# A change to a kernel

A Trainium2 kernel in raw Bass. Each change is traced through the code before it is run; then its result is given, and at the end why.

## The inputs

From the reference program:

~~~python
kernel_name = 'mk_perceiver_d1_seqx_r4_5c07e9'
~~~

The reference program's inputs, by name, type and shape:

~~~text
x: float32 [16, 64, 256]
ctx_1024: float32 [16, 256, 256]
L0_xattn_Wq: float32 [256, 256]
L0_xattn_Wk: float32 [256, 256]
L0_xattn_Wv: float32 [256, 256]
L0_attn_Wq: float32 [256, 256]
L0_attn_Wk: float32 [256, 256]
L0_attn_Wv: float32 [256, 256]
L0_attn_g_scale: float32 []
L0_ffn_gate_w: float32 [8, 256]
L0_ffn_lb_bias: float32 [8]
L0_ffn_expert_gate_w: float32 [8, 128, 256]
L0_ffn_expert_up_w: float32 [8, 128, 256]
L0_ffn_expert_down_w: float32 [8, 256, 128]
L0_ffn_shared_gate_w: float32 [256, 256]
L0_ffn_shared_up_w: float32 [256, 256]
L0_ffn_shared_down_w: float32 [256, 256]
~~~

## The kernel

This version passes the check below. Parts that the changes do not touch are left out, as marked.

~~~python
from contextlib import ExitStack
import concourse.bass as bass
from concourse import mybir
ALU = mybir.AluOpType
ACT = mybir.ActivationFunctionType
AX = mybir.AxisListType
F32 = mybir.dt.float32
F32R = mybir.dt.float32r
F16 = mybir.dt.float16
P = 128
D = 256
KC = D // P
BATCH = 16
SEQ = 64
CTX = 256
TOK = BATCH * SEQ
TILES = TOK // P
GB = P // SEQ
GK = GB * CTX
XH = 4
XD = D // XH
XP = XH // 2
SH = 16
SD = D // SH
SP_ = SH // 2
NE = 8
CH = 128
SHARED = 2
CHUNKS = SHARED + NE
# ... lines 30 to 39 left out
def build(nc, x, ctx_t, w_cross, w_self, g_scale, gate_w, lb_bias, w_ffn, ident32, ident16, rank, out):
    with ExitStack() as ctx:
# ... lines 42 to 45 left out
        id32 = sb("id32", [P, P])
# ... lines 47 to 56 left out
        gate_hl = [sb(f"gate_{n}", [P, KC, P], F32R) for n in ("hi", "lo")]
        xs = sb("xs", [P, TILES, D])
        wx_raw = sb("wx_raw", [P, 3, KC, D])
        wx = [sb(f"wx_{n}", [P, 3, KC, D], F32R) for n in ("hi", "lo")]
        ws_raw = sb("ws_raw", [P, KC, 3 * D])
        ws = [sb(f"ws_{n}", [P, KC, 3 * D], F32R) for n in ("hi", "lo")]
# ... lines 63 to 67 left out
        xn2 = sb("xn2", [P, D])
        xn3 = sb("xn3", [P, D])
        lnt = [sb(f"lnt_{n}", [P, KC, TOK], F32R) for n in ("hi", "lo")]
        ln2t = [sb(f"ln2t_{n}", [P, KC, P], F32R) for n in ("hi", "lo")]
        ctx_raw = [sb(f"ctx_raw{n}", [P, KC, GK]) for n in range(2)]
        cx = [sb(f"cx_{n}", [P, 2, KC, GK], F32R) for n in ("hi", "lo")]
        qbd = [sb(f"qbd_{n}", [P, XP, BATCH, P], F32R) for n in ("hi", "lo")]
        kt = [sb(f"kt_{n}", [P, XP, GK], F32R) for n in ("hi", "lo")]
        vx = [sb(f"vx_{n}", [P, 2, GK // P, XH, XD + 1], F16) for n in ("hi", "lo")]
        negmax = sb("negmax", [P, TILES, GB, XP])
        p32 = sb("p32", [P, GB, XP, CTX])
        ph = [sb(f"p_{n}", [P, GB, XP, CTX], F16) for n in ("hi", "lo")]
# ... lines 80 to 82 left out
        raw = sb("raw", [P, 2 * D])
        sq = sb("sq", [P, 2 * D])
# ... lines 85 to 89 left out
        rnorm = sb("rnorm", [P, 2, 2 * SH])
        unit = sb("unit", [P, 2, SH, SD])
        stack = [sb(f"stack_{n}", [P, SH, 4, SD], F16) for n in ("q", "k")]
        qt = sb("qt", [P, SP_, P], F16)
        kbd = sb("kbd", [P, SP_, GB, 2, SEQ], F16)
        vbd = [sb(f"vbd_{n}", [P, 3, GB, SP_, 2, SD + 1], F16) for n in ("hi", "lo")]
        s32 = sb("s32", [P, GB, SP_, SEQ])
        sh = [sb(f"s_{n}", [P, GB, SP_, SEQ], F16) for n in ("hi", "lo")]
        rsum2 = sb("rsum2", [P, TILES, SH])
        att2 = sb("att2", [P, D])
        et = sb("et", [NE, TOK])
        S = sb("S", [P, TILES, NE])
# ... lines 102 to 115 left out
        wf_own = [sb(f"wf_{n}", [P, 2, WC], F32R) for n in ("hi", "lo")]
# ... lines 117 to 122 left out
        ps = ctx.enter_context(nc.psum_tensor("ps", [P, 8, 512], F32))
        def bank(b):
            return ps[:, b, :]
# ... lines 126 to 136 left out
        ws_hi, ws_lo = sem("ws_hi"), sem("ws_lo")
        cx_hi, cx_lo = sem("cx_hi"), sem("cx_lo")
        wf_hi, wf_lo = sem("wf_hi"), sem("wf_lo")
        p_lo, s_lo, p_hi, s_hi = sem("p_lo"), sem("s_lo"), sem("p_hi"), sem("s_hi")
        newton_step, rnorm_ready = sem("newton_step"), sem("rnorm_ready")
# ... lines 142 to 145 left out
        ln2_turned, ln3_turned = sem("ln2_turned"), sem("ln3_turned")
        p_turned, pv_done, spv_done = sem("p_turned"), sem("pv_done"), sem("spv_done")
        qkv_done = sem("qkv_done")
        q_turned, k_turned = sem("q_turned"), sem("k_turned")
# ... lines 150 to 152 left out
        exp_done, sexp_done = sem("exp_done"), sem("sexp_done")
        ln2_hi, ln3_hi = sem("ln2_hi"), sem("ln3_hi")
        k_hi, v_hi, pt_ready = sem("k_hi"), sem("v_hi"), sem("pt_ready")
        raw_ready, sq_ready, sv_hi = sem("raw_ready"), sem("sq_ready"), sem("sv_hi")
        log_ready, guess_ready = sem("log_ready"), sem("guess_ready")
        kbd_ready, et_ready = sem("kbd_ready"), sem("et_ready")
# ... lines 159 to 162 left out
        xn1_ready, xn2_ready, xn3_ready = sem("xn1_ready"), sem("xn2_ready"), sem("xn3_ready")
        ln1_lo, q_lo = sem("ln1_lo"), sem("q_lo")
        negmax_ready = sem("negmax_ready")
        unit_ready, stack_hi, stack_ready = sem("unit_ready"), sem("stack_hi"), sem("stack_ready")
        ln2_lo, ln3_lo = sem("ln2_lo"), sem("ln3_lo")
        k_lo, v_lo, sv_lo = sem("k_lo"), sem("v_lo"), sem("sv_lo")
        ss_sum, ss_ready = sem("ss_sum"), sem("ss_ready")
        rsum_ready, att_ready, x_cross = sem("rsum_ready"), sem("att_ready"), sem("x_cross")
        rsum2_ready, att2_ready, x_self = sem("rsum2_ready"), sem("att2_ready"), sem("x_self")
        qt_ready = sem("qt_ready")
# ... lines 173 to 176 left out
        def tile_of(slot, lag):
            g = slot - lag
            return g if 0 <= g < TILES else None
        block = ctx.enter_context(nc.Block())
        @block.sync
        def _(sp):
# ... lines 183 to 190 left out
            for dst, src in ((id32[:, :], ident32), (id16[:, :], ident16), (rank_sb[:, :, :], rank),
                             (g_sb[:, :], g_scale), (bias_sb[:, :], lb_bias), (gate_raw[:, :, :], gate_w)):
                sp.dma_start(dst, src).then_inc(d_const, 16)
# ... lines 194 to 199 left out
            for c in range(CHUNKS):
# ... lines 201 to 205 left out
            for n in range(TILES // 2):
                sp.wait_ge(x_ffn, (CHUNKS - 1) * TILES + 2 * n + 2)
# ... lines 208 to 211 left out
        def _(pool):
            def split_hi(dst, src):
                return pool.tensor_scalar(dst, src, 1.0, 0.0, ALU.mult, ALU.add)
            def inverse_std(n, g0, g1, stats_done):
                pool.wait_ge(ln_stats[n], stats_done)
                pool.tensor_scalar(veps[n][:, g0:g1], meanvar[n][:, g0:g1, 1], 1.0, EPS_LN, ALU.mult, ALU.add
                                   ).then_inc(pool_veps, 1)
                count["veps"] += 1
                pool.wait_ge(pool_veps, count["veps"])
                pool.tensor_tensor(rstd[n][:, g0:g1], veps[n][:, g0:g1], minus_half[:, 0:g1 - g0], ALU.pow
                                   ).then_inc(rstd_ready[n], g1 - g0)
# ... lines 223 to 228 left out
            def context_lo(g):
                pool.wait_ge(cx_hi, g + 1)
                pool.tensor_tensor(cx[1][:, g % 2], ctx_raw[g % 2][:, :, :], cx[0][:, g % 2].bitcast(F32),
                                   ALU.subtract).then_inc(cx_lo, 1)
# ... lines 233 to 242 left out
            inverse_std(0, 0, TILES // 2, TILES // 2)
            inverse_std(0, TILES // 2, TILES, TILES)
# ... lines 245 to 250 left out
            pool.memset(kbd[:, :, :, :, :].bitcast(F32), 0.0).then_inc(zeroed, 1)
            for n in range(2):
                pool.memset(vbd[n][:, :, :, :, :, :], 0.0).then_inc(zeroed, 1)
            pool.wait_ge(zeroed, 8)
            for j in range(2):
                rows = slice(j * SEQ, (j + 1) * SEQ)
                pool.memset(vbd[0][rows, :, :, :, j, SD:], 1.0).then_inc(zeroed, 1)
                pool.wait_ge(zeroed, 9 + j)
            pool.wait_ge(d_ws, 16)
            split_hi(ws[0][:, :, :], ws_raw[:, :, :]).then_inc(ws_hi, 1)
            for i in range(SLOTS):
                g = tile_of(i, 1)
                if g is not None:
                    for b in range(GB):
# ... lines 265 to 267 left out
                        pool.tensor_tensor(ph[1][:, b], p32[:, b], ph[0][:, b], ALU.subtract).then_inc(p_lo, 1)
                g = tile_of(i, 4)
                if g is not None:
                    for b in range(GB):
                        pool.wait_ge(s_hi, GB * g + b + 1)
                        if g >= 1:
                            pool.wait_ge(spv_done, g)
                        pool.tensor_tensor(sh[1][:, b], s32[:, b], sh[0][:, b], ALU.subtract).then_inc(s_lo, 1)
# ... lines 276 to 279 left out
                if g is not None:
                    pool.wait_ge(ss_ready, g + 1)
                    if g >= 2:
                        pool.wait_ge(unit_ready, g - 1)
                    pool.wait_ge(guess_ready, g + 1)
                    pool.tensor_tensor(newton[:, :], guess[:, :], guess[:, :], ALU.mult).then_inc(newton_step, 1)
                    pool.wait_ge(newton_step, 3 * g + 1)
                    pool.tensor_tensor(newton[:, :], newton[:, :], ssm[:, :], ALU.mult).then_inc(newton_step, 1)
                    pool.wait_ge(newton_step, 3 * g + 2)
                    pool.tensor_scalar(newton[:, :], newton[:, :], -0.5, 1.5, ALU.mult, ALU.add
                                       ).then_inc(newton_step, 1)
# ... lines 291 to 302 stand in the diff
                chunk_hi(c)
        @block.scalar
        def _(act):
            def keys_hi(g):
                for m in range(XP):
                    act.wait_ge(k_done, XP * g + m + 1)
                    act.copy(kt[0][:, m, :], bank(m)).then_inc(k_hi, 1)
            def values_hi(g):
                for n in range(2):
                    act.wait_ge(v_done, (GK // P) * g + 2 * n + 2)
                    act.copy(vx[0][:, g % 2, 2 * n:2 * n + 2, :, 0:XD],
                             bank(3 - n).rearrange("p (t h d) -> p t h d", t=2, h=XH)).then_inc(v_hi, 1)
            act.preload_act_table_set("natural_log_exp_and_others")
            for n in (1, 2, 0):
                act.wait_ge(d_wx[n], 16)
                act.copy(wx[0][:, n], wx_raw[:, n]).then_inc(wx_hi, 1)
            keys_hi(0)
            values_hi(0)
            for n in range(TILES // 2):
                act.wait_ge(ln1_turned, 2 * (n + 1))
                act.copy(lnt[0][:, :, n * 2 * P:(n + 1) * 2 * P].rearrange("p c (t m) -> p t c m", t=2),
                         bank(4 + n).rearrange("p (t c m) -> p t c m", t=2, c=KC)).then_inc(ln1_hi, 1)
            act.wait_ge(zeroed, 1)
            act.wait_ge(const_ready, 3)
            for half in range(2):
                for m in range(XP):
                    act.wait_ge(q_done, 2 * half + m + 1)
                    src = bank(2 * half + m).rearrange("p (b q) -> p b q", q=SEQ)
                    for j in range(2):
                        rows = slice(j * XD, (j + 1) * XD)
                        act.activation(qbd[0][rows, m, half * 8:half * 8 + 8, j * SEQ:(j + 1) * SEQ], src[rows],
                                       ACT.Copy, scale=XSCALE).then_inc(q_hi, 1)
            for i in range(SLOTS):
                g = tile_of(i, 1)
                if g is not None:
                    for b in range(GB):
                        act.wait_ge(negmax_ready, GB * g + b + 1)
                        if g >= 1:
                            act.wait_ge(p_lo, GB * (g - 1) + b + 1)
                        for m in range(XP):
# ... lines 343 to 348 stand in the diff
                        act.wait_ge(ss_done, GB * g + b + 1)
                        if g >= 1:
# ... lines 351 to 389 stand in the diff
                    if g >= 1:
                        act.wait_ge(rnorm_ready, g)
                    act.activation(logs[:, :], ssm[:, :], ACT.Ln, scale=LOG_LIFT).then_inc(log_ready, 1)
# ... lines 393 to 408 stand in the diff
                               bias=bias_neg[:, 0:1], scale=-1.0).then_inc(et_ready, 1)
            act.wait_ge(p_lo, GB * TILES)
            act.wait_ge(s_done, GB * TILES)
            for c in range(CHUNKS):
                for n in range(2):
                    act.wait_ge(gate_done, 2 * c + n + 1)
                    if c >= 1:
                        act.wait_ge(h_ready, 2 * (c - 1) + n + 1)
                    act.activation(sg[:, n], bank(n), ACT.Silu).then_inc(sg_ready, 1)
                for n in range(2):
# ... lines 419 to 421 left out
                    act.copy(hh[0][:, c % 2, n * HALF:(n + 1) * HALF], h32[:, n]).then_inc(h_hi, 1)
        @block.vector
        def _(dve):
            count = {"stat": 0, "route": 0}
            def layernorm_stats(n, g):
                dve.bn_stats(stats[n][:, g, :], xs[:, g, :]).then_inc(stat_ready, 1)
                count["stat"] += 1
                dve.wait_ge(stat_ready, count["stat"])
                dve.bn_aggr(meanvar[n][:, g, :], stats[n][:, g, :]).then_inc(ln_stats[n], 1)
            def normalize(n, g, dst, ready):
                dve.wait_ge(rstd_ready[n], g + 1)
                dve.wait_ge(ln_stats[n], g + 1)
                dve.tensor_scalar(dst, xs[:, g, :], meanvar[n][:, g, 0:1], rstd[n][:, g:g + 1],
                                  ALU.subtract, ALU.mult).then_inc(ready, 1)
            def weights_lo(k, n):
                dve.wait_ge(wx_hi, k + 1)
                dve.tensor_tensor(wx[1][:, n], wx_raw[:, n], wx[0][:, n].bitcast(F32), ALU.subtract
                                  ).then_inc(wx_lo, 1)
            def keys_lo(g):
                for m in range(XP):
                    dve.wait_ge(k_hi, XP * g + m + 1)
                    dve.tensor_tensor(kt[1][:, m, :], bank(m), kt[0][:, m, :].bitcast(F32), ALU.subtract
                                      ).then_inc(k_lo, 1)
            def values_lo(g):
                for n in range(2):
                    dve.wait_ge(v_hi, 2 * g + n + 1)
                    view = (slice(None), g % 2, slice(2 * n, 2 * n + 2), slice(None), slice(0, XD))
                    dve.tensor_tensor(vx[1][view], bank(3 - n).rearrange("p (t h d) -> p t h d", t=2, h=XH),
                                      vx[0][view], ALU.subtract).then_inc(v_lo, 1)
            def context_lo(g):
                dve.wait_ge(cx_hi, g + 1)
                dve.tensor_tensor(cx[1][:, g % 2], ctx_raw[g % 2][:, :, :], cx[0][:, g % 2].bitcast(F32),
                                  ALU.subtract).then_inc(cx_lo, 1)
            def chunk_lo(c):
                dve.wait_ge(wf_hi, c + 1)
                if c >= WBUF:
                    dve.wait_ge(down_done, TILES * (c - WBUF + 1))
                dve.tensor_tensor(wf[1][c % WBUF], wf_raw[c % 2], wf[0][c % WBUF].bitcast(F32),
                                  ALU.subtract).then_inc(wf_lo, 1)
            def ln1_part(n):
                dve.wait_ge(ln1_hi, n + 1)
                cols = slice(n * 2 * P, (n + 1) * 2 * P)
                dve.tensor_tensor(lnt[1][:, :, cols].rearrange("p c (t m) -> p t c m", t=2),
                                  bank(4 + n).rearrange("p (t c m) -> p t c m", t=2, c=KC),
                                  lnt[0][:, :, cols].bitcast(F32).rearrange("p c (t m) -> p t c m", t=2),
                                  ALU.subtract).then_inc(ln1_lo, 1)
# ... lines 468 to 474 left out
            for g in range(TILES):
                dve.wait_ge(d_x[g // (TILES // 2)], 16)
                layernorm_stats(0, g)
            keys_lo(0)
            weights_lo(2, 0)
            for g in range(2):
                normalize(0, g, xn1[:, g, :], xn1_ready)
            values_lo(0)
            for g in range(2, TILES):
                dve.wait_ge(ln1_turned, g - 1)
                normalize(0, g, xn1[:, g % 2, :], xn1_ready)
# ... lines 486 to 489 left out
            dve.tensor_scalar(g_shift[:, :], g_sb[:, :], -1.0, None, ALU.mult).then_inc(const_ready, 1)
            dve.tensor_scalar(bias_neg[:, :], bias_sb[:, :], -1.0, None, ALU.mult).then_inc(const_ready, 1)
# ... lines 492 to 495 left out
            for half in range(2):
                for m in range(XP):
                    src = bank(2 * half + m).rearrange("p (b q) -> p b q", q=SEQ)
                    for j in range(2):
                        rows = slice(j * XD, (j + 1) * XD)
                        view = (rows, m, slice(half * 8, half * 8 + 8), slice(j * SEQ, (j + 1) * SEQ))
                        dve.wait_ge(q_hi, 4 * half + 2 * m + j + 1)
                        dve.scalar_tensor_tensor(out=qbd[1][view], in0=src[rows], scalar=XSCALE,
                                                 in1=qbd[0][view].bitcast(F32), op0=ALU.mult, op1=ALU.subtract
                                                 ).then_inc(q_lo, 1)
            dve.wait_ge(ws_hi, 1)
            dve.tensor_tensor(ws[1][:, :, :], ws_raw[:, :, :], ws[0][:, :, :].bitcast(F32), ALU.subtract
                              ).then_inc(ws_lo, 1)
# ... lines 509 to 511 left out
            dve.tensor_tensor(gate_hl[1][:, :, 0:NE], gate_raw[:, :, :], gate_hl[0][:, :, 0:NE].bitcast(F32),
                              ALU.subtract).then_inc(const_ready, 1)
            def add_attention(g, psum, heads, hd, rs, scaled, rs_ready, scaled_ready, x_done):
                dve.reciprocal(rs[:, g, :], psum[:, :, hd]).then_inc(rs_ready, 1)
                dve.wait_ge(rs_ready, g + 1)
                if g >= 1:
                    dve.wait_ge(x_done, g)
                dve.tensor_tensor(scaled[:, :].rearrange("p (h d) -> p h d", h=heads), psum[:, :, 0:hd],
                                  rs[:, g, :].unsqueeze(2).to_broadcast([P, heads, hd]), ALU.mult
                                  ).then_inc(scaled_ready, 1)
                dve.wait_ge(scaled_ready, g + 1)
                dve.tensor_tensor(xs[:, g, :], xs[:, g, :], scaled[:, :], ALU.add).then_inc(x_done, 1)
                dve.wait_ge(x_done, g + 1)
            for i in range(SLOTS):
                g = tile_of(i, 1)
                if g is not None:
                    for b in range(GB):
# ... lines 529 to 544 stand in the diff
                        dve.wait_ge(exp_done, GB * g + b + 1)
# ... lines 546 to 551 stand in the diff
                        dve.wait_ge(sexp_done, GB * g + b + 1)
                        if g >= 1:
                            dve.wait_ge(spv_done, g)
                        dve.tensor_copy(sh[0][:, b], s32[:, b]).then_inc(s_hi, 1)
# ... lines 556 to 600 stand in the diff
                    if g >= 1:
                        dve.wait_ge(ss_ready, g)
                    dve.tensor_reduce(ss[:, :], sq[:, :].rearrange("p (h d) -> p h d", d=SD), AX.X, ALU.add
                                      ).then_inc(ss_sum, 1)
                    dve.wait_ge(ss_sum, g + 1)
# ... lines 606 to 615 stand in the diff
                g = tile_of(i, 1)
                if g is not None:
                    dve.wait_ge(pv_done, g + 1)
                    add_attention(g, bank(2)[:, 0:XH * (XD + 1)].rearrange("p (h d) -> p h d", h=XH), XH, XD,
                                  rsum, att, rsum_ready, att_ready, x_cross)
                    layernorm_stats(1, g)
                if i in (SLOTS - 3, SLOTS - 2):
                    chunk_lo(i - (SLOTS - 3))
# ... lines 624 to 627 left out
            def over_experts(a):
                return a[:, :].unsqueeze(2).to_broadcast([P, TILES, NE])
            def over_tiles(a):
                return a[:, :].unsqueeze(1).to_broadcast([P, TILES, NE])
            def pick_first(src, best, hot):
                step(dve.tensor_reduce(best[:, :], src[:, :, :], AX.X, ALU.max))
                step(dve.tensor_tensor(r1[:, :, :], src[:, :, :], over_experts(best), ALU.is_equal))
                step(dve.tensor_tensor(r1[:, :, :], r1[:, :, :], rank_sb[:, :, :], ALU.mult))
                step(dve.tensor_reduce(pick[:, :], r1[:, :, :], AX.X, ALU.max))
                step(dve.tensor_tensor(hot[:, :, :], r1[:, :, :], over_experts(pick), ALU.is_equal))
            def gate_times_up(c):
                for n in range(2):
# ... lines 640 to 644 left out
                    dve.tensor_tensor(h32[:, n], sg[:, n], bank(2 + n), ALU.mult).then_inc(h_ready, 1)
                for n in range(2):
                    dve.wait_ge(h_hi, 2 * c + n + 1)
                    dve.tensor_tensor(hh[1][:, c % 2, n * HALF:(n + 1) * HALF], h32[:, n],
                                      hh[0][:, c % 2, n * HALF:(n + 1) * HALF].bitcast(F32), ALU.subtract
                                      ).then_inc(h_lo, 1)
            def add_chunk(c):
                for t in range(TILES):
# ... lines 653 to 655 left out
                    y = bank(4 + t // 2)[:, (t % 2) * D:(t % 2 + 1) * D]
                    if c < SHARED:
                        ins = dve.tensor_tensor(xs[:, t, :], y, xs[:, t, :], ALU.add)
                    else:
                        ins = dve.scalar_tensor_tensor(out=xs[:, t, :], in0=y,
                                                       scalar=coef[:, t, c - SHARED:c - SHARED + 1],
                                                       in1=xs[:, t, :], op0=ALU.mult, op1=ALU.add)
                    ins.then_inc(x_ffn, 1)
            dve.wait_ge(s_lo, GB * TILES)
# ... lines 665 to 670 left out
            step(dve.scalar_tensor_tensor(out=rest[:, :, :], in0=onehot[0][:, :, :], scalar=-2.0, in1=S[:, :, :],
                                          op0=ALU.mult, op1=ALU.add))
# ... lines 673 to 677 left out
            step(dve.tensor_tensor(r1[:, :, :], S[:, :, :], tally[:, :, 1, :], ALU.mult))
            dve.tensor_tensor(tally[:, :, 0, :], r1[:, :, :], over_experts(rden), ALU.mult).then_inc(tally_ready, 1)
            gate_times_up(1)
            dve.wait_ge(tally_done, 1)
            step(dve.tensor_reduce(total[:, :], bank(7)[:, 0:TILES * 2 * NE].rearrange("p (t e) -> p e t", t=TILES),
                                   AX.X, ALU.add))
            step(dve.tensor_scalar(cnt[:, :], total[:, NE:], 1.0, None, ALU.max))
            step(dve.reciprocal(rcnt[:, :], cnt[:, :]))
# ... lines 686 to 696 stand in the diff
                n = 0
                for c in range(k):
                    for a, b in PARTS:
                        mm = pe.matmul(dst, lhs(a, c), rhs(b, c), start=(n == 0), stop=(n == 3 * k - 1))
                        n += 1
                return mm
            pe.wait_ge(d_const, 16 * 6)
            def keys(g):
                pe.wait_ge(cx_lo, g + 1)
                for m in range(XP):
                    product(bank(m), lambda a, c: wx[a][:, 1, c, m * P:(m + 1) * P],
                            lambda b, c: cx[b][:, g % 2, c, :], KC).then_inc(k_done, 1)
            def values(t, g):
                product(bank(3 - t // 2)[:, (t % 2) * D:(t % 2 + 1) * D],
                        lambda a, c: cx[a][:, g % 2, c, t * P:(t + 1) * P],
                        lambda b, c: wx[b][:, 2, c, :], KC).then_inc(v_done, 1)
            pe.wait_ge(wx_lo, 1)
            keys(0)
# ... lines 715 to 718 left out
            for t in range(TILES):
                pe.wait_ge(xn1_ready, t + 1)
                for c in range(KC):
                    o = ((t % 2) * KC + c) * P
                    mm = pe.transpose(bank(4 + t // 2)[:, o:o + P], xn1[:, t % 2, c * P:(c + 1) * P], id32[:, :])
                mm.then_inc(ln1_turned, 1)
            pe.wait_ge(wx_lo, 3)
            for half in range(2):
                pe.wait_ge(ln1_lo, 2 * (half + 1))
                pe.wait_ge(k_lo, XP) if half == 0 else pe.wait_ge(v_lo, 2)
                for m in range(XP):
                    product(bank(2 * half + m),
                            lambda a, c: wx[a][:, 0, c, m * P:(m + 1) * P],
                            lambda b, c: lnt[b][:, c, half * HALF:(half + 1) * HALF], KC).then_inc(q_done, 1)
            for i in range(1, SLOTS):
                g = tile_of(i, 1)
                if g is not None:
# ... lines 736 to 755 stand in the diff
                                           qt[:, a, b * SEQ:(b + 1) * SEQ], start=True, stop=True)
# ... lines 757 to 795 stand in the diff
                        pe.wait_ge(p_lo, GB * g + b + 1)
                        v = bank(4 + b).bitcast(F16)
                        for s in range(2):
                            for c in range(KC):
                                for m in range(XP):
# ... lines 801 to 850 stand in the diff
                                         lambda a, c: pt[:, b, a, c, h, :],
                                         lambda r, c: vx[r][:, g % 2, b * KC + c, h, :], KC)
                    mm.then_inc(pv_done, 1)
            pe.wait_ge(const_ready, 10)
            for n in range(2):
                pe.wait_ge(ln3_lo, (n + 1) * TILES // 2)
                product(bank(4 + n), lambda a, c: gate_hl[a][:, c, :],
                        lambda b, c: lnt[b][:, c, n * HALF:(n + 1) * HALF], KC).then_inc(logits_done, 1)
            def gate_and_up(c):
                pe.wait_ge(wf_lo, c + 1)
                for n in range(2):
                    for u, done in enumerate((gate_done, up_done)):
# ... lines 863 to 865 left out
                        product(bank(2 * u + n),
                                lambda a, k: wf[a][c % WBUF][:, (u * KC + k) * CH:(u * KC + k + 1) * CH],
                                lambda b, k: lnt[b][:, k, n * HALF:(n + 1) * HALF], KC).then_inc(done, 1)
            def down(c):
                pe.wait_ge(h_lo, 2 * (c + 1))
                for t in range(TILES):
                    if c >= 1:
                        pe.wait_ge(x_ffn, TILES * (c - 1) + 2 * (t // 2) + 2)
                    product(bank(4 + t // 2)[:, (t % 2) * D:(t % 2 + 1) * D],
                            lambda a, k: hh[a][:, c % 2, t * P:(t + 1) * P],
                            lambda b, k: wf[b][c % WBUF][:, 2 * KC * CH:], 1).then_inc(down_done, 1)
            gate_and_up(0)
            for t in range(TILES):
                pe.wait_ge(et_ready, t // (TILES // 2) + 1)
                pe.transpose(bank(6)[:, t * NE:(t + 1) * NE], et[:, t * P:(t + 1) * P], id32[0:NE, 0:NE]
# ... lines 881 to 887 left out
            for c in range(CHUNKS):
                if 2 <= c + 1 < CHUNKS:
# ... lines 890 to 894 left out
def kernel(x, ctx_1024, L0_xattn_Wq, L0_xattn_Wk, L0_xattn_Wv, L0_attn_Wq, L0_attn_Wk, L0_attn_Wv,
# ... lines 896 to 905 left out
    ctx_t = np.asarray(ctx_1024).reshape(TILES, GB, CTX, KC, P).transpose(0, 4, 3, 1, 2).reshape(TILES, P, KC, GK)
# ... lines 907 to 911 left out
    arrays = {
        "x_tokens": np.asarray(x).reshape(TOK, D),
        "ctx_t": ctx_t,
        "w_cross": np.stack([chunks(w) for w in (L0_xattn_Wq, L0_xattn_Wk, L0_xattn_Wv)], axis=1),
# ... lines 916 to 919 left out
        "w_ffn": np.stack(w_ffn),
# ... lines 921 to 928 left out
    out = nc.dram_tensor("out", (TOK, D), F32, kind="ExternalOutput").ap()
    build(nc, *args, out)
    r = run_bass_kernel_spmd(nc, [arrays], core_ids=[0])
    return r.results[0]["out"].reshape(BATCH, SEQ, D)
~~~

## The check

Each version is built for the chip and then run in the instruction-level simulator with its race detector on. The run must end, and the outputs must be finite and agree with the reference within bounds. A version can fail by a data race, a semaphore race, a deadlock, NaN or inf, wrong values, a read of memory that it has not written, or a refusal by the build. The simulator fills memory that was never written with NaN and refuses most reads of bytes that still belong to an earlier tile. The race detector takes semaphore waits and drains, with what follows from them, as order. Queue order serves between TensorE's matmuls and transposes, except in the row-tile case below; on another engine it does not order a compute instruction's write after an earlier compute instruction's read, whatever the distance. It also counts as data races, when nothing orders them, two engines on one PSUM bank and 32-partition quadrant, reads included; two matmuls from different row tiles of one tiling mode into one bank and quadrant; and two Pool instructions in which different Q7 cores both read or both write the same 16 partitions, the cores being counted from each operand's start partition. A wait on an engine's compute instruction covers its earlier compute instructions. Most reads of SBUF or PSUM bytes last written under another tensor's name are refused, padding included.

## Change 1, to the kernel above

~~~diff
--- before.py
+++ after.py
@@ -291,12 +291,12 @@
                     pool.wait_ge(newton_step, 3 * g + 3)
                     pool.tensor_tensor(rnorm[:, g % 2, :], newton[:, :], guess[:, :], ALU.mult
                                        ).then_inc(rnorm_ready, 1)
+                g = tile_of(i, 4)
+                if g is not None:
+                    inverse_std(2, g, g + 1, g + 1)
                 g = tile_of(i, 1)
                 if g is not None:
                     inverse_std(1, g, g + 1, g + 1)
-                g = tile_of(i, 4)
-                if g is not None:
-                    inverse_std(2, g, g + 1, g + 1)
                 if i in (SLOTS - 3, SLOTS - 2):
                     chunk_hi(i - (SLOTS - 3))
             for c in range(2, CHUNKS):
@@ -343,6 +343,8 @@
                             ins = act.activation(p32[:, b, m], bank(4 + b)[:, m * CTX:(m + 1) * CTX], ACT.Exp,
                                                  bias=negmax[:, g, b, m:m + 1])
                         ins.then_inc(exp_done, 1)
+                if 1 <= i < TILES:
+                    keys_hi(i)
                 g = tile_of(i, 4)
                 if g is not None:
                     for b in range(GB):
@@ -351,39 +353,48 @@
                             act.wait_ge(s_lo, GB * (g - 1) + b + 1)
                         act.activation(s32[:, b], bank(6 + b).rearrange("p (a q) -> p a q", q=SEQ), ACT.Exp,
                                        bias=g_shift[:, 0:1], scale=g_sb[:, 0:1]).then_inc(sexp_done, 1)
-                g = tile_of(i, 2)
-                if g is not None:
-                    act.wait_ge(ln2_turned, g + 1)
-                    act.copy(ln2t[0][:, :, :], bank(2)[:, 0:D].rearrange("p (c m) -> p c m", c=KC)
+                if 1 <= i < TILES:
+                    values_hi(i)
+                g2, g3 = tile_of(i, 2), tile_of(i, 5)
+                if g3 is not None:
+                    act.wait_ge(ln3_turned, g3 + 1)
+                if g2 is not None:
+                    act.wait_ge(ln2_turned, g2 + 1)
+                    act.copy(ln2t[0][:, :, :], bank(6)[:, D:2 * D].rearrange("p (c m) -> p c m", c=KC)
                              ).then_inc(ln2_hi, 1)
-                g = tile_of(i, 5)
-                if g is not None:
-                    act.wait_ge(ln3_turned, g + 1)
-                    act.copy(lnt[0][:, :, g * P:(g + 1) * P], bank(3)[:, 0:D].rearrange("p (c m) -> p c m", c=KC)
+                if g3 is not None:
+                    act.copy(lnt[0][:, :, g3 * P:(g3 + 1) * P], bank(6)[:, 0:D].rearrange("p (c m) -> p c m", c=KC)
                              ).then_inc(ln3_hi, 1)
-                if 1 <= i < TILES:
-                    keys_hi(i)
-                    values_hi(i)
                 g = tile_of(i, 1)
                 if g is not None:
                     for b in range(GB):
                         act.wait_ge(p_turned, GB * g + b + 1)
                         act.copy(pt[:, b].rearrange("p s c h q -> p (s c h q)"), bank(4 + b).bitcast(F16)
                                  ).then_inc(pt_ready, 1)
+                g = tile_of(i, 3)
+                if g is not None:
+                    act.wait_ge(q_turned, g + 1)
+                    act.copy(qt[:, :, :].rearrange("p a q -> p (a q)"), bank(7).bitcast(F16)
+                             ).then_inc(qt_ready, 1)
+                    act.wait_ge(k_turned, g + 1)
+                    src = bank(1).bitcast(F16).rearrange("p (a b k) -> p a b k", a=SP_, b=GB)
+                    for j in range(2):
+                        rows = slice(j * 4 * SD, (j + 1) * 4 * SD)
+                        act.copy(kbd[rows, :, :, j, :], src[rows]).then_inc(kbd_ready, 1)
                 g = tile_of(i, 2)
                 if g is not None:
                     act.wait_ge(qkv_done, 2 * g + 1)
                     if g >= 1:
                         act.wait_ge(unit_ready, g)
                         act.wait_ge(ss_sum, g)
+                    act.activation(sq[:, :], bank(0), ACT.Square).then_inc(sq_ready, 1)
                     act.copy(raw[:, :], bank(0)).then_inc(raw_ready, 1)
-                    act.activation(sq[:, :], bank(0), ACT.Square).then_inc(sq_ready, 1)
                     act.wait_ge(qkv_done, 2 * g + 2)
                     if g == 0:
                         act.wait_ge(zeroed, 10)
                     for b in range(GB):
                         for j in range(2):
-                            src = bank(1)[b * SEQ:(b + 1) * SEQ, 0:D].rearrange("p (a j d) -> p a j d", j=2, d=SD)
+                            src = bank(6)[b * SEQ:(b + 1) * SEQ, 0:D].rearrange("p (a j d) -> p a j d", j=2, d=SD)
                             act.copy(vbd[0][j * SEQ:(j + 1) * SEQ, g % 3, b, :, j, 0:SD], src[:, :, j]
                                      ).then_inc(sv_hi, 1)
                     act.wait_ge(ss_ready, g + 1)
@@ -393,16 +404,6 @@
                     act.wait_ge(log_ready, g + 1)
                     act.activation(guess[:, :], logs[:, :], ACT.Exp, scale=-0.5, bias=half_log[:, 0:1]
                                    ).then_inc(guess_ready, 1)
-                g = tile_of(i, 3)
-                if g is not None:
-                    act.wait_ge(q_turned, g + 1)
-                    act.copy(qt[:, :, :].rearrange("p a q -> p (a q)"), bank(7).bitcast(F16)
-                             ).then_inc(qt_ready, 1)
-                    act.wait_ge(k_turned, g + 1)
-                    src = bank(5).bitcast(F16).rearrange("p (a b k) -> p a b k", a=SP_, b=GB)
-                    for j in range(2):
-                        rows = slice(j * 4 * SD, (j + 1) * 4 * SD)
-                        act.copy(kbd[rows, :, :, j, :], src[rows]).then_inc(kbd_ready, 1)
             for n in range(2):
                 act.wait_ge(logits_done, n + 1)
                 act.activation(et[:, n * HALF:(n + 1) * HALF], bank(4 + n)[0:NE, :], ACT.Exp,
@@ -529,16 +530,16 @@
                         dve.wait_ge(s_done, GB * g + b + 1)
                         dve.tensor_reduce(negmax[:, g, b, :], bank(4 + b).rearrange("p (m k) -> p m k", m=XP),
                                           AX.X, ALU.max, negate=True).then_inc(negmax_ready, 1)
-                g = tile_of(i, 5)
-                if g is not None:
+                g = tile_of(i, 3)
+                if g is not None:
+                    dve.wait_ge(rnorm_ready, g + 1)
+                    dve.wait_ge(raw_ready, g + 1)
                     if g >= 1:
-                        dve.wait_ge(ln3_turned, g)
-                    normalize(2, g, xn3[:, :], xn3_ready)
-                g = tile_of(i, 2)
-                if g is not None:
-                    if g >= 1:
-                        dve.wait_ge(ln2_turned, g)
-                    normalize(1, g, xn2[:, :], xn2_ready)
+                        dve.wait_ge(stack_ready, 2 * g)
+                    dve.tensor_tensor(unit[:, :, :, :].rearrange("p a h d -> p (a h) d"),
+                                      raw[:, :].rearrange("p (h d) -> p h d", d=SD),
+                                      rnorm[:, g % 2, :].unsqueeze(2).to_broadcast([P, 2 * SH, SD]), ALU.mult
+                                      ).then_inc(unit_ready, 1)
                 g = tile_of(i, 1)
                 if g is not None:
                     for b in range(GB):
@@ -546,6 +547,32 @@
                         if g >= 1:
                             dve.wait_ge(p_turned, GB * g)
                         dve.tensor_copy(ph[0][:, b], p32[:, b]).then_inc(p_hi, 1)
+                g = tile_of(i, 2)
+                if g is not None:
+                    if g >= 1:
+                        dve.wait_ge(ln2_turned, g)
+                    normalize(1, g, xn2[:, :], xn2_ready)
+                g = tile_of(i, 5)
+                if g is not None:
+                    if g >= 1:
+                        dve.wait_ge(ln3_turned, g)
+                    normalize(2, g, xn3[:, :], xn3_ready)
+                if 1 <= i < TILES:
+                    keys_lo(i)
+                g = tile_of(i, 3)
+                if g is not None:
+                    twice = [unit[:, a].unsqueeze(2).to_broadcast([P, SH, 2, SD]) for a in range(2)]
+                    views = [stack[a][:, :, :, :].rearrange("p h (u w) d -> p h u w d", u=2) for a in range(2)]
+                    his = [views[0][:, :, :, 0, :], views[1][:, :, 0, :, :]]
+                    los = [views[0][:, :, :, 1, :], views[1][:, :, 1, :, :]]
+                    dve.wait_ge(unit_ready, g + 1)
+                    if g >= 1:
+                        dve.wait_ge(k_turned, g)
+                    for a in range(2):
+                        dve.tensor_copy(his[a], twice[a]).then_inc(stack_hi, 1)
+                    for a in range(2):
+                        dve.wait_ge(stack_hi, 2 * g + a + 1)
+                        dve.tensor_tensor(los[a], twice[a], his[a], ALU.subtract).then_inc(stack_ready, 1)
                 g = tile_of(i, 4)
                 if g is not None:
                     for b in range(GB):
@@ -556,45 +583,16 @@
                 g = tile_of(i, 2)
                 if g is not None:
                     dve.wait_ge(ln2_hi, g + 1)
-                    dve.tensor_tensor(ln2t[1][:, :, :], bank(2)[:, 0:D].rearrange("p (c m) -> p c m", c=KC),
+                    dve.tensor_tensor(ln2t[1][:, :, :], bank(6)[:, D:2 * D].rearrange("p (c m) -> p c m", c=KC),
                                       ln2t[0][:, :, :].bitcast(F32), ALU.subtract).then_inc(ln2_lo, 1)
                 g = tile_of(i, 5)
                 if g is not None:
                     cols = slice(g * P, (g + 1) * P)
                     dve.wait_ge(ln3_hi, g + 1)
-                    dve.tensor_tensor(lnt[1][:, :, cols], bank(3)[:, 0:D].rearrange("p (c m) -> p c m", c=KC),
+                    dve.tensor_tensor(lnt[1][:, :, cols], bank(6)[:, 0:D].rearrange("p (c m) -> p c m", c=KC),
                                       lnt[0][:, :, cols].bitcast(F32), ALU.subtract).then_inc(ln3_lo, 1)
                 if 1 <= i < TILES:
-                    keys_lo(i)
-                g = tile_of(i, 3)
-                if g is not None:
-                    dve.wait_ge(rnorm_ready, g + 1)
-                    dve.wait_ge(raw_ready, g + 1)
-                    if g >= 1:
-                        dve.wait_ge(stack_ready, 2 * g)
-                        dve.wait_ge(k_turned, g)
-                    dve.tensor_tensor(unit[:, :, :, :].rearrange("p a h d -> p (a h) d"),
-                                      raw[:, :].rearrange("p (h d) -> p h d", d=SD),
-                                      rnorm[:, g % 2, :].unsqueeze(2).to_broadcast([P, 2 * SH, SD]), ALU.mult
-                                      ).then_inc(unit_ready, 1)
-                    dve.wait_ge(unit_ready, g + 1)
-                    twice = [unit[:, a].unsqueeze(2).to_broadcast([P, SH, 2, SD]) for a in range(2)]
-                    views = [stack[a][:, :, :, :].rearrange("p h (u w) d -> p h u w d", u=2) for a in range(2)]
-                    his = [views[0][:, :, :, 0, :], views[1][:, :, 0, :, :]]
-                    los = [views[0][:, :, :, 1, :], views[1][:, :, 1, :, :]]
-                    for a in range(2):
-                        dve.tensor_copy(his[a], twice[a]).then_inc(stack_hi, 1)
-                    for a in range(2):
-                        dve.wait_ge(stack_hi, 2 * g + a + 1)
-                        dve.tensor_tensor(los[a], twice[a], his[a], ALU.subtract).then_inc(stack_ready, 1)
-                if 1 <= i < TILES:
                     values_lo(i)
-                g = tile_of(i, 4)
-                if g is not None:
-                    dve.wait_ge(spv_done, g + 1)
-                    add_attention(g, bank(6)[:, 0:SH * (SD + 1)].rearrange("p (h d) -> p h d", h=SH), SH, SD,
-                                  rsum2, att2, rsum2_ready, att2_ready, x_self)
-                    layernorm_stats(2, g)
                 g = tile_of(i, 2)
                 if g is not None:
                     dve.wait_ge(sq_ready, g + 1)
@@ -606,10 +604,18 @@
                     if g >= 1:
                         dve.wait_ge(rnorm_ready, g)
                     dve.tensor_scalar(ssm[:, :], ss[:, :], EPS_NORM ** 2, None, ALU.max).then_inc(ss_ready, 1)
+                g = tile_of(i, 4)
+                if g is not None:
+                    dve.wait_ge(spv_done, g + 1)
+                    add_attention(g, bank(3)[:, 0:SH * (SD + 1)].rearrange("p (h d) -> p h d", h=SH), SH, SD,
+                                  rsum2, att2, rsum2_ready, att2_ready, x_self)
+                    layernorm_stats(2, g)
+                g = tile_of(i, 2)
+                if g is not None:
                     dve.wait_ge(sv_hi, 4 * (g + 1))
                     for b in range(GB):
                         for j in range(2):
-                            src = bank(1)[b * SEQ:(b + 1) * SEQ, 0:D].rearrange("p (a j d) -> p a j d", j=2, d=SD)
+                            src = bank(6)[b * SEQ:(b + 1) * SEQ, 0:D].rearrange("p (a j d) -> p a j d", j=2, d=SD)
                             view = (slice(j * SEQ, (j + 1) * SEQ), g % 3, b, slice(None), j, slice(0, SD))
                             dve.tensor_tensor(vbd[1][view], src[:, :, j], vbd[0][view], ALU.subtract
                                               ).then_inc(sv_lo, 1)
@@ -686,11 +692,11 @@
             step(dve.tensor_tensor(wmean[:, :], total[:, 0:NE], rcnt[:, :], ALU.mult))
             step(dve.tensor_tensor(coef[:, :, :], tally[:, :, 1, :], over_tiles(wmean), ALU.mult))
             for c in range(CHUNKS):
+                if c + 2 < CHUNKS:
+                    chunk_lo(c + 2)
                 if 2 <= c + 1 < CHUNKS:
                     gate_times_up(c + 1)
                 add_chunk(c)
-                if c + 2 < CHUNKS:
-                    chunk_lo(c + 2)
         @block.tensor
         def _(pe):
             def product(dst, lhs, rhs, k):
@@ -736,20 +742,25 @@
                     pe.wait_ge(k_lo, XP * (g + 1))
                     if g == 0:
                         pe.wait_ge(q_lo, 8)
-                    if tile_of(i - 1, 3) is not None:
-                        pe.wait_ge(kbd_ready, 2 * (tile_of(i - 1, 3) + 1))
                     for b in range(GB):
                         for m in range(XP):
                             mm = product(bank(4 + b)[:, m * CTX:(m + 1) * CTX],
                                          lambda a, c: qbd[a][:, m, GB * g + b, :],
                                          lambda r, c: kt[r][:, m, b * CTX:(b + 1) * CTX], 1)
                         mm.then_inc(s_done, 1)
+                g = tile_of(i, 0)
+                if g is not None:
+                    if tile_of(i - 1, 2) is not None:
+                        pe.wait_ge(raw_ready, tile_of(i - 1, 2) + 1)
+                    if tile_of(i - 1, 3) is not None:
+                        pe.wait_ge(kbd_ready, 2 * (tile_of(i - 1, 3) + 1))
+                    keys(g)
+                if tile_of(i - 1, 2) is not None:
+                    pe.wait_ge(sv_lo, 4 * (tile_of(i - 1, 2) + 1))
                 g = tile_of(i, 4)
                 if g is not None:
                     pe.wait_ge(kbd_ready, 2 * (g + 1))
                     pe.wait_ge(qt_ready, g + 1)
-                    if g >= 1:
-                        pe.wait_ge(att2_ready, g)
                     for b in range(GB):
                         for a in range(SP_):
                             mm = pe.matmul(bank(6 + b)[:, a * SEQ:(a + 1) * SEQ], kbd[:, a, b, :, :],
@@ -757,39 +768,26 @@
                         mm.then_inc(ss_done, 1)
                 g = tile_of(i, 0)
                 if g is not None:
-                    last = tile_of(i - 1, 2)
-                    if last is not None:
-                        pe.wait_ge(sq_ready, last + 1)
-                        pe.wait_ge(sv_lo, 4 * (last + 1))
-                    keys(g)
-                g = tile_of(i, 5)
-                if g is not None:
-                    pe.wait_ge(v_lo, 2 * min(i, TILES))
-                    pe.wait_ge(xn3_ready, g + 1)
-                    if g >= 1:
-                        pe.wait_ge(ln3_lo, g)
-                    for c in range(KC):
-                        mm = pe.transpose(bank(3)[:, c * P:(c + 1) * P], xn3[:, c * P:(c + 1) * P], id32[:, :])
-                    mm.then_inc(ln3_turned, 1)
-                g = tile_of(i, 2)
-                if g is not None:
-                    pe.wait_ge(xn2_ready, g + 1)
-                    pe.wait_ge(att_ready, g + 1)
-                    for c in range(KC):
-                        mm = pe.transpose(bank(2)[:, c * P:(c + 1) * P], xn2[:, c * P:(c + 1) * P], id32[:, :])
-                    mm.then_inc(ln2_turned, 1)
-                g = tile_of(i, 0)
-                if g is not None:
                     if i == 1:
                         pe.wait_ge(q_lo, 8)
+                    pe.wait_ge(v_lo, 2 * g)
                     for t in range(GK // P):
-                        if t == 0 and tile_of(i, 5) is not None:
-                            pe.wait_ge(ln3_lo, tile_of(i, 5) + 1)
-                        if t == 0:
-                            pe.wait_ge(v_lo, 2 * g)
-                        if t == 2 and tile_of(i, 2) is not None:
-                            pe.wait_ge(ln2_lo, tile_of(i, 2) + 1)
+                        if t == 0 and tile_of(i - 1, 4) is not None:
+                            pe.wait_ge(att2_ready, tile_of(i - 1, 4) + 1)
+                        if t == 2 and tile_of(i - 1, 1) is not None:
+                            pe.wait_ge(att_ready, tile_of(i - 1, 1) + 1)
                         values(t, g)
+                if tile_of(i, 4) is not None:
+                    pe.wait_ge(sexp_done, GB * (tile_of(i, 4) + 1))
+                for lag, xn, xn_ready, half, turned in ((5, xn3, xn3_ready, 0, ln3_turned),
+                                                        (2, xn2, xn2_ready, 1, ln2_turned)):
+                    g = tile_of(i, lag)
+                    if g is not None:
+                        pe.wait_ge(xn_ready, g + 1)
+                        for c in range(KC):
+                            o = (half * KC + c) * P
+                            mm = pe.transpose(bank(6)[:, o:o + P], xn[:, c * P:(c + 1) * P], id32[:, :])
+                        mm.then_inc(turned, 1)
                 g = tile_of(i, 1)
                 if g is not None:
                     for b in range(GB):
@@ -801,50 +799,51 @@
                                     o = ((s * KC + c) * XP + m) * P
                                     mm = pe.transpose(v[:, o:o + P], ph[s][:, b, m, c * P:(c + 1) * P], id16[:, :])
                         mm.then_inc(p_turned, 1)
-                g = tile_of(i, 4)
-                if g is not None:
-                    pe.wait_ge(s_lo, GB * (g + 1))
-                    pe.wait_ge(sv_lo, 4 * (g + 1))
-                    for b in range(GB):
-                        for a in range(SP_):
-                            w = 2 * (SD + 1)
-                            mm = product(bank(6)[b * SEQ:(b + 1) * SEQ, a * w:(a + 1) * w],
-                                         lambda s, c: sh[s][:, b, a, :],
-                                         lambda r, c: vbd[r][:, g % 3, b, a, :, :], 1)
-                    mm.then_inc(spv_done, 1)
-                g = tile_of(i, 2)
-                if g is not None:
-                    pe.wait_ge(ws_lo, 1)
-                    pe.wait_ge(ln2_lo, g + 1)
+                g = tile_of(i, 3)
+                if g is not None:
                     pe.wait_ge(k_lo, XP * (min(i, TILES - 1) + 1))
-                    if g >= 1:
-                        pe.wait_ge(sv_lo, 4 * g)
-                        pe.wait_ge(sq_ready, g)
-                    for n, (lo, hi) in enumerate(((0, 2 * D), (2 * D, 3 * D))):
-                        product(bank(n)[:, 0:hi - lo], lambda a, c: ln2t[a][:, c, :],
-                                lambda b, c: ws[b][:, c, lo:hi], KC).then_inc(qkv_done, 1)
-                g = tile_of(i, 3)
-                if g is not None:
-                    if tile_of(i, 4) is not None:
-                        pe.wait_ge(sexp_done, GB * (tile_of(i, 4) + 1))
-                    pe.wait_ge(pt_ready, GB * min(i, TILES))
-                    for n, (st, b, turned) in enumerate(((stack[0], 7, q_turned), (stack[1], 5, k_turned))):
+                    for n, (st, b, turned) in enumerate(((stack[0], 7, q_turned), (stack[1], 1, k_turned))):
                         pe.wait_ge(stack_ready, 2 * g + n + 1)
-                        if g >= 1:
-                            pe.wait_ge(qt_ready, g) if n == 0 else pe.wait_ge(kbd_ready, 2 * g)
                         v = bank(b).bitcast(F16)
                         flat = st[:, :, :, :].rearrange("p h u d -> p (h u d)")
                         for a in range(SP_):
                             mm = pe.transpose(v[:, a * P:(a + 1) * P], flat[:, a * P:(a + 1) * P], id16[:, :])
                         mm.then_inc(turned, 1)
+                g = tile_of(i, 2)
+                if g is not None:
+                    pe.wait_ge(ws_lo, 1)
+                    pe.wait_ge(ln2_lo, g + 1)
+                    pe.wait_ge(k_lo, XP * (min(i, TILES - 1) + 1))
+                    if g >= 1:
+                        pe.wait_ge(raw_ready, g)
+                    if tile_of(i, 5) is not None:
+                        pe.wait_ge(ln3_lo, tile_of(i, 5) + 1)
+                    for b, lo, hi in ((0, 0, 2 * D), (6, 2 * D, 3 * D)):
+                        product(bank(b)[:, 0:hi - lo], lambda a, c: ln2t[a][:, c, :],
+                                lambda b, c: ws[b][:, c, lo:hi], KC).then_inc(qkv_done, 1)
+                g = tile_of(i, 4)
+                if g is not None:
+                    pe.wait_ge(s_lo, GB * (g + 1))
+                    pe.wait_ge(sv_lo, 4 * (g + 1))
+                    if g >= 1:
+                        pe.wait_ge(att2_ready, g)
+                    if i < TILES:
+                        pe.wait_ge(v_lo, 2 * i + 1)
+                    for b in range(GB):
+                        for a in range(SP_):
+                            w = 2 * (SD + 1)
+                            mm = product(bank(3)[b * SEQ:(b + 1) * SEQ, a * w:(a + 1) * w],
+                                         lambda s, c: sh[s][:, b, a, :],
+                                         lambda r, c: vbd[r][:, g % 3, b, a, :, :], 1)
+                    mm.then_inc(spv_done, 1)
                 g = tile_of(i, 1)
                 if g is not None:
                     pe.wait_ge(pt_ready, GB * (g + 1))
                     pe.wait_ge(v_lo, 2 * (min(i, TILES - 1) + 1))
                     if g == 0:
                         pe.wait_ge(zeroed, 3)
-                    if i >= TILES:
-                        pe.wait_ge(ln2_lo, tile_of(i, 2) + 1)
+                    else:
+                        pe.wait_ge(att_ready, g)
                     for b in range(GB):
                         for h in range(XH):
                             mm = product(bank(2)[b * SEQ:(b + 1) * SEQ, h * (XD + 1):(h + 1) * (XD + 1)],
~~~

### Trace

1. Hunks in order.
- Pool: `inverse_std(2,...)` now precedes `inverse_std(1,...)`.
- ACT: `keys_hi(i)` moves before the self exp, and `values_hi(i)` after it. The ln2 copy reads bank 6 columns D:2D and the ln3 copy bank 6 columns 0:D, after both waits. The qt/kbd copies move up, with kbd read from bank 1 (was 5). `sq` is issued before `raw`. The V source becomes bank 6 (was 1).
- DVE: `unit` comes first, xn2 before xn3, `keys_lo` and the stack split earlier. ln2_lo and ln3_lo read bank 6. Self attention comes from bank 3, after the ss block, and sv_lo reads bank 6.
- DVE tail: `chunk_lo(c + 2)` moves to the head of its trip.
- PE: new waits guard keys, self scores and values. Both layer-norm transposes go to bank 6, k_turned to bank 1, qkv to banks 0 and 6, self PV to bank 3. Order becomes stacks, qkv, self PV, cross PV.

2. Slot range: the lags reach 5 and TILES = 8, so the last useful slot is 12. The line defining SLOTS is left out. Slot i has g1=i-1, g2=i-2, g3=i-3, g4=i-4, g5=i-5.

3. Does the new order hang? Middle trip, slot 5, on PE.
- Scores g1=4 wait k_lo 10, from slot 4.
- keys(5) waits raw_ready 3 and kbd_ready 4, both from ACT in slot 4.
- sv_lo 12 comes from DVE in slot 4. Self scores g4=1 wait kbd_ready 4 and qt_ready 2.
- values(5) waits v_lo 10, att2_ready 1 and att_ready 4, all from slot 4.
- The transposes wait sexp_done 4, xn3_ready 1 and xn2_ready 4. DVE gives the last two after `unit` and p_hi, which need only exp_done of this slot and rnorm of the previous one.
- The p transposes wait p_lo. The stacks wait k_lo 12, and DVE's keys_lo(5) needs only k_hi from keys(5). qkv waits ln2_lo 4 and ln3_lo 1. spv waits v_lo 11, the n=0 half of values_lo(5). pv waits pt_ready 10.
- ACT waits k_done, ss_done, v_done, turned, p_turned, q_turned, k_turned, qkv_done, in PE's order except that each is issued without needing a later ACT result.
No cycle shows. In slot 1, g2 to g5 are None and only keys, values, scores and cross PV run, so the first trip is free of one too.

4. Banks 0 and 1. Keys(i) overwrites bank 0 after the square and the raw copy. `raw_ready` now sits on the later ACT instruction, and a wait on it covers the square. DVE's last bank 0 and 1 reads are covered by k_lo. k_turned into bank 1 follows `pe.wait_ge(k_lo, XP * (min(i, TILES - 1) + 1))`, and the kbd_ready wait clears it before the next keys. These banks hold.

5. Banks 2 and 3. Values t=0 in bank 3 waits `att2_ready` of tile i-5, the last reader of self PV. Self PV waits v_lo 2i+1, which covers DVE's read of bank 3, and att2_ready g in the late trips. Bank 2 has att_ready before t=2 and v_lo before cross PV. Closed.

6. Bank 6, PE side. Self scores follow the sv_lo wait, the transposes follow sexp_done, and qkv V follows ln2_lo and ln3_lo. Is there a wait after the ln3 transpose when no qkv follows? In slot 10, g2=8 is None, so `pe.wait_ge(ln3_lo, tile_of(i, 5) + 1)` is skipped while g5=5 is transposed. In slot 11, g4=7 writes bank 6 after kbd_ready 16 and qt_ready 8 only. These prove ACT's ln3 copy of tile 5, which is earlier on ACT. They lead back to stack_ready 16 on DVE, which is issued before DVE's ln3_lo of tile 5. s_lo 14 leads to s_hi, also earlier; att2_ready 6 is from slot 9. Nothing printed orders DVE's read of bank 6 for tile 5 before the PE write of tile 7: a possible PSUM conflict.

7. Bank 6, ACT against DVE, where two readers now share a bank. First trip holding both tiles: slot 5, g2=3, g3 (as named on ACT, lag 5)=0. ACT waits ln3_turned 1 and ln2_turned 4, then issues:
`act.copy(ln2t[0]..., bank(6)[:, D:2 * D]...).then_inc(ln2_hi, 1)`
`act.copy(lnt[0]..., bank(6)[:, 0:D]...).then_inc(ln3_hi, 1)`
DVE issues `dve.wait_ge(ln2_hi, g + 1)`, that is 4, then `tensor_tensor(ln2t[1], bank(6)[:, D:2 * D], ...)`. The first copy's increment releases DVE. Does anything keep ACT's second copy away from that DVE read? ACT has no wait between its copies and none on ln2_lo. DVE waits ln3_hi 1 only after the ln2 subtraction. The waits before that on ACT (exp_done, k_hi, sexp_done, and raw_ready 3 from slot 4) all belong to ACT instructions ahead of the ln3 copy. So ACT's read of columns 0:D and DVE's read of columns D:2D are unordered, on all 128 partitions of one bank. The Trainium skill's PSUM page says two engines on one bank and quadrant collide even when both read and their columns differ. Previously these were banks 2 and 3. The same pair recurs in slots 5 to 9.

8. Other shared readers. The V copies (ACT) against sv_lo (DVE): DVE waits all four, `sv_hi, 4 * (g + 1)`, so ACT is out of bank 6. In keys_hi/keys_lo and values_hi/values_lo the two halves stay in separate banks. The negmax read precedes exp through negmax_ready. None adds a conflict.

9. Remaining moves. `sq` before `raw` changes no guard on the buffers: unit_ready g and ss_sum g stand ahead of both. The pool swap waits ln_stats[2], which DVE makes before the cross add of the same slot. `chunk_lo(c + 2)` may wait down_done; at c=0 PE's down(0) needs h_lo 2, already done before the loop if the left-out lines call gate_times_up(0). WBUF is not printed, so nothing is claimed from it. No new tensor is made, and the operands stay ACT, DVE or PE on PSUM with one PSUM input each.

10. Weighing. No hang or build refusal appears. The bank 6 overlap of step 7 is released by ln2_hi itself in slot 5 and has no ordering on any schedule. The slot 10/11 gap of step 6 comes later. The race detector should report a PSUM bank conflict between the ACT ln3 copy and the DVE ln2 subtraction.

Verdict before the run: it fails with a data race (chance of passing: 4 in 100).

### Result

The version failed with a data race.

~~~text
PsumBankConflict: PSUM bank conflict (core 0): DVE READ(ps) and the earlier Activation READ(ps) both use PSUM bank 6, partitions 0-31, and nothing orders them: the earlier instruction is Activation instruction #106 and engine DVE is only synchronized with Activation instructions through #105.
Prior Instruction I-641 : ACT TensorCopy out=[dt.float32r@lnt_hi_set:[[2048, 128], [1024, 2], [1, 128]]] in=[dt.float32@ps_set+3072:[[4096, 128], [1, 256]]]  update:S[ln3_hi]++1
Current Instruction I-1339 : DVE TensorTensor wait:S[ln2_hi]>=4 out=[dt.float32r@ln2t_lo_set:[[256, 128], [1, 256]]] in=[dt.float32@ps_set+3328:[[4096, 128], [1, 256]], dt.float32@ln2t_hi_set:[[256, 128], [1, 256]]] op=AluOpType.subtract  update:S[ln2_lo]++1
~~~

## Trying a fix

Step 7 found this: Activation #106 is the ln3 copy (I-641), DVE I-1339 waits only `ln2_hi` 4, covering #105. The subtraction must wait for `ln3_hi` too. Step 6's gap is the same slip: slot 11's self scores need `ln3_lo` 6.

~~~diff
--- before.py
+++ after.py
@@ -584,4 +584,6 @@
                 if g is not None:
                     dve.wait_ge(ln2_hi, g + 1)
+                    if tile_of(i, 5) is not None:
+                        dve.wait_ge(ln3_hi, tile_of(i, 5) + 1)
                     dve.tensor_tensor(ln2t[1][:, :, :], bank(6)[:, D:2 * D].rearrange("p (c m) -> p c m", c=KC),
                                       ln2t[0][:, :, :].bitcast(F32), ALU.subtract).then_inc(ln2_lo, 1)
@@ -758,4 +760,6 @@
                 if tile_of(i - 1, 2) is not None:
                     pe.wait_ge(sv_lo, 4 * (tile_of(i - 1, 2) + 1))
+                if tile_of(i - 1, 5) is not None:
+                    pe.wait_ge(ln3_lo, tile_of(i - 1, 5) + 1)
                 g = tile_of(i, 4)
                 if g is not None:
~~~

DVE now enters bank 6 only after both ACT copies, and ACT's next read there follows `qkv_done`, which needs `ln2_lo` and `ln3_lo`. TensorE leaves tile 5's DVE read alone in slot 11. Neither wait closes a cycle: ACT issues the ln3 copy without a DVE result after its ln2 copy, and `ln3_lo` 6 belongs to slot 10. The remaining risk is a second fault in left-out lines, such as the tail's buffer guards. Chance of passing: 86 in 100.

The patched version passed the check.

The pass bears out both waits together; no run tested either alone, so the slot 11 hazard rests on the code, and the patched version was not run on a chip. The patch cures the fault. It gives up the overlap of ACT's ln3 copy with DVE's ln2 subtraction in slots 5 to 9. PE's new wait binds in slot 11; in slots 6 to 10 the qkv products had already waited for the same count.

## Why change 1 failed

The deciding rule is that two engines may not be on one bank and quadrant together, reads included. The check states it, and the Trainium skill's PSUM page measured it for ScalarE and VectorE reads in disjoint columns. Before the change the reads lay in banks 2 and 3, so `ln2_hi` was enough. On a chip, reads that overlap would raise the error and mostly return wrong data (not run).

The trace in hindsight. The verdict was right. Step 7 decided it: slot, tiles, bank and semaphore value all match the message.

Two false statements stand in step 3. It says `unit` and `p_hi` "need only exp_done of this slot and rnorm of the previous one". In slot 5 they also wait raw_ready 3, stack_ready 4 and p_turned 8. All three come from slot 4, so the conclusion about cycles stands. It also says that in slot 1 only keys, values, scores and cross PV run. PE's p transposes of tile 0 run there too, between values and cross PV, and their printed wait is on `p_lo` of that tile, so no cycle follows.

Step 6 named a second fault, which holds by the code. The failing run stopped at the first one and does not show it; the patched version closes it.

Steps 2 and 9 met left-out lines (SLOTS, WBUF, the first `gate_times_up`). The patched version's pass answers step 3's hang question in the simulator.

To carry over. When tiles that had separate PSUM banks are packed into one, check every pair of engines that touch the same 32-partition quadrant of that bank, disjoint columns and read against read included. A semaphore from one engine's first read does not cover the next read it issues. Check the last trips too, where a stage that carried a wait no longer runs.
